# A change to a kernel

A Trainium2 kernel in raw Bass. Each change is traced through the code before it is run; then its result is given, and at the end why.

## The inputs

From the reference program:

~~~python
kernel_name = 'mk_conv_attn_hybrid_d2_conv_nchw256_r4_a270c8'
~~~

The reference program's inputs, by name, type and shape:

~~~text
x: float32 [4, 64, 16, 16]
L0_conv_ln2d_w: float32 [64]
L0_conv_ln2d_b: float32 [64]
L0_conv_inproj_w: float32 [64, 64]
L0_conv_inproj_b: float32 [64]
L0_conv_dw2d_w: float32 [64, 3, 3]
L0_conv_dw2d_b: float32 [64]
L0_conv_ssm_ln_w: float32 [64]
L0_conv_ssm_ln_b: float32 [64]
L0_conv_ssm_in_w: float32 [256, 64]
L0_conv_ssm_in_b: float32 [256]
L0_conv_ssm_dw_w: float32 [128, 3]
L0_conv_ssm_dw_b: float32 [128]
L0_conv_ssm_out_w: float32 [64, 128]
L0_conv_ssm_out_b: float32 [64]
L0_conv_outproj_w: float32 [64, 64]
L0_conv_outproj_b: float32 [64]
L1_attn_W_qkv: float32 [192, 64]
L1_attn_b_qkv: float32 [192]
L1_attn_kln_w: float32 [16, 1, 4]
L1_attn_kln_b: float32 [16, 1, 4]
L1_attn_vln_w: float32 [16, 1, 4]
L1_attn_vln_b: float32 [16, 1, 4]
L1_attn_W_proj: float32 [64, 64]
L1_attn_b_proj: float32 [64]
L1_ffn_Wg: float32 [64, 8]
L1_ffn_bg: float32 [8]
L1_ffn_W1: float32 [8, 64, 256]
L1_ffn_b1: float32 [8, 256]
L1_ffn_W2: float32 [8, 256, 64]
L1_ffn_b2: float32 [8, 64]
~~~

## The kernel

This version passes the check below. Parts that the changes do not touch are left out, as marked.

~~~python
from contextlib import ExitStack
import concourse.bass as bass
from concourse import mybir
F32 = mybir.dt.float32
F32R = mybir.dt.float32r
BF16 = mybir.dt.bfloat16
I32 = mybir.dt.int32
ALU = mybir.AluOpType
ACT = mybir.ActivationFunctionType
AX = mybir.AxisListType
LN_EPS_CONV = 1e-6
LN_EPS_TOKEN = 1e-5
STD_EPS_HEAD = 1e-5
TINY_VARIANCE = 1e-19
CLAMP = 1e4
# ... lines 16 to 19 left out
 V_OUT_B, V_Q_B, V_PROJ_B, V_KLN_W, V_KLN_B, V_SSM_DW) = range(16)
# ... lines 21 to 23 left out
def conv_attention_moe(nc: bass.Bass, a: dict, shapes: dict, out: bass.AP):
    B, C, H, W = shapes["x"]
    L = H * W
    P = 128
    PAIRS = B // 2
    T = L // P
    HID = shapes["L0_conv_ssm_in_w"][0] // 2
    HEADS, _, HC = shapes["L1_attn_kln_w"]
    E, _, FH = shapes["L1_ffn_W1"]
# ... lines 33 to 38 left out
    with ExitStack() as ctx:
        def sb(name, shape, dt=F32):
            return ctx.enter_context(nc.sbuf_tensor(name, shape, dt))
# ... lines 42 to 45 left out
        psT = ps("psT", [P, PAIRS, 512])
        psM = ps("psM", [P, PAIRS, 512])
        psA = ps("psA", [P, PAIRS, 512])
        psB = ps("psB", [P, PAIRS, 512])
# ... lines 50 to 62 left out
        proj_w = late[:, 4 * P:5 * P]
        outproj_dup = late[:, 5 * P:5 * P + C]
        kv_bias = late[:, 5 * P + C:7 * P + C]
        vln_w = late[:, 7 * P + C:8 * P + C]
        vln_b = late[:, 8 * P + C:9 * P + C]
        v_end = 9 * P + C
        gate_w = late[:, v_end:v_end + E]
        gate_b = late[:, v_end + E:v_end + 2 * E]
        warm = sb("warm", [P, P], BF16)
# ... lines 72 to 86 stand in the diff
        rev8 = sb("rev8", [P, E])
        center = sb("center", [P, P])
        mean_of = sb("mean_of", [P, P])
# ... lines 90 to 95 left out
        sout_w = sb("sout_w", [P, 3, P])
        sout_b = sb("sout_b", [P, 1])
# ... lines 98 to 105 stand in the diff
        mv = sb("mv", [P, PAIRS, 4, 2])
        cen_sq = sb("cen_sq", [P, PAIRS, L])
# ... lines 108 to 113 left out
        norm_d = sb("norm_d", [P, PAIRS, 2 * T, 2, C])
# ... lines 115 to 126 left out
        xa_c = sb("xa_c", [P, PAIRS, L])
        x1_xa = sb("x1_xa", [P, PAIRS, L])
        kv_sq = sb("kv_sq", [P, PAIRS, T, 2 * P])
        ss = sb("ss", [P, PAIRS, T * 4 * HEADS])
        ss_ln = sb("ss_ln", [P, PAIRS, T * 4 * HEADS])
# ... lines 132 to 146 stand in the diff
        xl = sb("xl", [P, PAIRS, 2 * L], F32R)
        lg = sb("lg", [P, PAIRS, 4, E])
# ... lines 149 to 164 left out
        gates_t = sb("gates_t", [P, PAIRS, T, 2, E])
# ... lines 166 to 170 left out
        part_sum = sb("part_sum", [P, 2, L])
        fin = sb("fin", [P, PAIRS, L])
# ... lines 173 to 184 stand in the diff
        Q = {n: [sem(f"{n}_{h}") for h in range(PAIRS)] for n in pair_names}
        def per_q(ap):
            return ap.rearrange("p (q l) -> p q l", q=2)
        def cols(i, n=1):
            return vec[:, i:i + n]
        def hidden_bank(c):
            return (psA, psB)[c % 2][:, c // 2 % 2, :]
        def copies_bank(h):
            return (psM, psT)[h][:, h, :]
# ... lines 194 to 197 left out
        def _(sp):
# ... lines 199 to 201 left out
            sp.dma_start(late[:, :], a["late"]).then_inc(S["late_in"], 16)
# ... lines 203 to 221 left out
        def _(pool):
            def identity():
                nc.gpsimd.memset(ident[:, :], 0.0).then_inc(S["ident0"], 1)
                pool.wait_ge(S["ident0"], 1)
                nc.gpsimd.affine_select(out=ident[:, :], in_=ident[:, :], compare_op=ALU.not_equal, fill=1.0, base=0,
                                        pattern=[[-1, P]], channel_multiplier=1).then_inc(S["ident_ok"], 1)
# ... lines 228 to 231 left out
            def borders_less_bias():
                pool.wait_ge(S["in_b_ok"], 1)
                pool.wait_ge(S["zeros_ok"], 1)
                for edge in (zpad[:, :, 0:H + 2:H + 1, :], zpad[:, :, 1:H + 1, 0:W + 2:W + 1]):
                    nc.gpsimd.tensor_scalar(edge, edge, in_b[:, 0:1], -1.0, ALU.add, ALU.mult).then_inc(S["border_ok"], 1)
            def ones_everywhere():
                nc.gpsimd.memset(ones[:, :], 1.0).then_inc(S["ones_ok"], 1)
# ... lines 239 to 245 stand in the diff
                               allow_small_or_imprecise_dtypes=True).then_inc(S["rev_ok"], 1)
            def mask_of_heads():
                hm = head_mask[:, :].rearrange("p (g d) -> p g d", d=HC)
                nc.gpsimd.memset(head_mask[:, :], 1.0 / L).then_inc(S["mask0"], 1)
                pool.wait_ge(S["mask0"], 1)
                nc.gpsimd.affine_select(out=hm, in_=hm, compare_op=ALU.is_ge, fill=0.0, base=0,
                                        pattern=[[-HC, P // HC], [0, HC]], channel_multiplier=1)\
                    .then_inc(S["mask1"], 1)
                pool.wait_ge(S["mask1"], 1)
                nc.gpsimd.affine_select(out=hm, in_=hm, compare_op=ALU.is_ge, fill=0.0, base=HC - 1,
                                        pattern=[[HC, P // HC], [0, HC]], channel_multiplier=-1)\
                    .then_inc(S["mask_ok"], 1)
            def ssm_out_weights():
                pool.wait_ge(S["early_in"], 16)
                pool.wait_ge(S["ssm_in"], 16)
                for tap, (fwd, bwd) in enumerate(((0, 2), (1, 1), (2, 0))):
                    for d, k in enumerate((fwd, bwd)):
                        nc.gpsimd.tensor_scalar(sout_w[:, tap, d * C:(d + 1) * C], sout_raw[:, d * C:(d + 1) * C],
                                                cols(V_SSM_DW + k), None, ALU.mult).then_inc(S["sout_w_ok"], 1)
            def wrap_columns(h):
                pool.wait_ge(S["u_ok"], 2 * h + 2)
                pool.wait_ge(S["zeros_ok"], 3)
                nc.gpsimd.tensor_copy(u_sb[:, h, :, 1:W], u_sb[:, h, :, L:L + W - 1]).then_inc(S["u_left"], 1)
                nc.gpsimd.tensor_copy(u_sb[:, h, :, L + W:L + 2 * W - 1],
                                      u_sb[:, h, :, W + 1:2 * W]).then_inc(S["u_right"], 1)
                pool.wait_ge(S["u_right"], h + 1)
# ... lines 272 to 281 left out
            def attention_residual(h):
                pool.wait_ge(S["x1_ok"], h + 1)
                pool.wait_ge(Q["c_norm"][h], 2)
                nc.gpsimd.tensor_tensor(x1_xa[:, h, :], x1[:, h, :], xa_c[:, h, :], ALU.add).then_inc(S["x1xa_ok"], 1)
                pool.wait_ge(S["x1xa_ok"], h + 1)
            def token_rsqrt(h):
                pool.wait_ge(Q["t2_mv"][h], 1)
                pool.wait_ge(S["half_ok"], 1)
                nc.gpsimd.tensor_scalar(var_eps[:, h, :], mv[:, h, :, 1], LN_EPS_TOKEN, None, ALU.add)\
                    .then_inc(S["vare_ok"], 1)
                pool.wait_ge(S["vare_ok"], h + 1)
                nc.gpsimd.tensor_tensor(rstd4[:, h, :], var_eps[:, h, :], minus_half[:, :], ALU.pow)\
                    .then_inc(Q["t2_rstd"][h], 1)
            def accumulate(i):
                h = i // (E // 2)
                pool.wait_ge(S["prod_ok"], 2 * i + 2)
                if i % (E // 2) == 0:
                    pool.wait_ge(S["t2_ok"], h + 1)
                    nc.gpsimd.tensor_tensor(acc[:, h, 0, :], t2[:, h, :], prod[:, 0, :], ALU.add).then_inc(S["acc_ok"], 1)
                    nc.gpsimd.tensor_copy(acc[:, h, 1, :], prod[:, 1, :]).then_inc(S["acc_ok"], 1)
                else:
                    pool.wait_ge(S["acc_ok"], 2 * i)
                    nc.gpsimd.tensor_tensor(acc[:, h, :, :], acc[:, h, :, :], prod[:, 2 * i % 4:2 * i % 4 + 2, :],
                                            ALU.add).then_inc(S["acc_ok"], 2)
# ... lines 306 to 308 left out
            zero_borders()
            borders_less_bias()
# ... lines 311 to 316 stand in the diff
            ones_beside_values()
            bad_dirs(1, 0)
# ... lines 319 to 334 left out
        def _(act):
            act.dma_start(early[:, :], a["early"]).then_inc(S["early_in"], 16)
            nc.scalar.preload_act_table_set("natural_log_exp_and_others")
            def center_squares(n, h):
                act.wait_ge(Q["cen_ps"][h], n + 1)
                nc.scalar.activation(cen_sq[:, h, :], psT[:, h, 0:L], ACT.Square).then_inc(Q["sq_ok"][h], 1)
            def rsqrt(n, h, eps):
                act.wait_ge(Q["var_ps"][h], n + 1)
                nc.scalar.activation(lnv[:, h, :], psT[:, h, L:2 * L], ACT.Ln, bias=eps).then_inc(Q["t_lnv"][h], 1)
# ... lines 344 to 360 left out
            def ssm_weights():
                act.wait_ge(S["ssm_in"], 16)
                act.wait_ge(S["early_in"], 16)
                nc.scalar.activation(ssm_w[:, :, :, :].rearrange("p g q o -> p (g q) o"), ssm_in[:, 0:4, :], ACT.Copy,
                                     scale=cols(V_LN1_W)).then_inc(S["ssm_w_ok"], 1)
            def ssm_biases():
# ... lines 367 to 369 left out
                nc.scalar.activation(ssm_b[:, 1:2], psB[:, 1, 1:2], ACT.Identity, bias=cols(V_SSM_G_B))\
# ... lines 371 to 373 left out
                nc.scalar.activation(sout_b0[:, :], psB[:, 1, 2:3], ACT.Identity, bias=cols(V_SSM_OUT_B))\
# ... lines 375 to 377 left out
                nc.scalar.mul(out_b[:, :], cols(V_OUT_B), 1.0 / CLAMP).then_inc(S["out_b_ok"], 1)
            def ssm_gate(h, q):
                act.wait_ge(S["ag_ps"], 2 * h + q + 1)
                act.wait_ge(S["ssm_nb_ok"], 1)
                nc.scalar.activation(gate_s[:, h, q, :], (psA, psB)[q][:, h, L:2 * L], ACT.Exp, bias=ssm_nb[:, :],
                                     scale=-1.0).then_inc(S["expg_ok"], 1)
                act.wait_ge(S["expg_ok"], 2 * h + q + 1)
                nc.scalar.activation(gate_s[:, h, q, :], gate_s[:, h, q, :], ACT.Ln, bias=1.0).then_inc(S["lng_ok"], 1)
                act.wait_ge(S["lng_ok"], 2 * h + q + 1)
                nc.scalar.activation(gate_s[:, h, q, :], gate_s[:, h, q, :], ACT.Exp, scale=-1.0)\
                    .then_inc(S["sig_ok"], 1)
            def w1_high(i):
                act.wait_ge(S["w1_in"], 16)
                nc.scalar.copy(w1_hl[:, 2 * i:2 * i + 2, :], w1_nat[:, 2 * i:2 * i + 2, :]).then_inc(S["w1h_ok"], 1)
            def gate_high():
                act.wait_ge(S["late_in"], 16)
# ... lines 394 to 400 stand in the diff
                nc.scalar.activation(dirs_sign[:, h, k, :], bank, ACT.Sign, bias=sout_b[:, 0:1],
                                     scale=1.0 / CLAMP).then_inc(S["dsign_ok"], 1)
            def conv_out(h):
                act.wait_ge(S["out_ps"], h + 1)
                act.wait_ge(S["out_b_ok"], 1)
                nc.scalar.activation(o_sb[:, h, :], psM[:, h, 0:L], ACT.Identity, bias=out_b[:, 0:1],
                                     scale=1.0 / CLAMP).then_inc(S["o_ok"], 1)
# ... lines 408 to 414 stand in the diff
                act.wait_ge(S["ss_ok"], 2 * h + 2)
                nc.scalar.activation(ss_ln[:, h, :], ss[:, h, :], ACT.Ln, scale=1.0 / (HC - 1),
                                     bias=TINY_VARIANCE).then_inc(S["ssln_ok"], 1)
                act.wait_ge(S["ssln_ok"], h + 1)
                nc.scalar.activation(std[:, h, :], ss_ln[:, h, :], ACT.Exp, scale=0.5).then_inc(S["std_ok"], 1)
                act.wait_ge(S["std_ok"], h + 1)
# ... lines 421 to 426 stand in the diff
            def query_out(h):
                act.wait_ge(S["query_ps"], h + 1)
                nc.scalar.activation(query[:, h, :], psM[:, h, L:2 * L], ACT.Identity, bias=cols(V_Q_B))\
                             .then_inc(S["query_ok"], 1)
            def proj_gelu(h):
                act.wait_ge(S["p_ps"], h + 1)
                nc.scalar.activation(gelu_p[:, h, :], psM[:, h, 0:L], ACT.Gelu, bias=cols(V_PROJ_B))\
                             .then_inc(S["gelu_ok"], 1)
            def token_high(h):
                act.wait_ge(S["xdup_ps"], h + 1)
                nc.scalar.copy(xh[:, h, :], copies_bank(h)).then_inc(S["xh_ok"], 1)
            def hidden_gelu(n):
# ... lines 439 to 441 left out
                nc.scalar.activation(hs[:, n % RING, :], hidden_bank(n), ACT.Gelu,
                                     bias=cols(V_B1 + n % (E * CK))).then_inc(S["h_ok"], 1)
            def gate_tanh(h):
                act.wait_ge(S["ld_ok"], h + 1)
                nc.scalar.activation(th[:, h, :, :], ld[:, h, :, :], ACT.Tanh, scale=0.5).then_inc(S["th_ok"], 1)
# ... lines 447 to 470 left out
            w1_high(0)
            w1_high(1)
# ... lines 473 to 478 stand in the diff
            center_squares(2, 0)
            rsqrt(2, 0, LN_EPS_TOKEN)
# ... lines 481 to 487 left out
            query_out(0)
            w1_high(2)
# ... lines 490 to 495 stand in the diff
            nc.scalar.preload_act_table_set("gelu_and_others")
            query_out(1)
            token_high(0)
            hidden_gelu(0)
# ... lines 500 to 505 stand in the diff
            hidden_gelu(6)
            hidden_gelu(7)
# ... lines 508 to 535 left out
        def _(pe):
# ... lines 537 to 582 left out
            def convolution(h, first, last):
                if first == 0:
                    pe.wait_ge(S["z_ok"], h + 1)
                    pe.wait_ge(S["border_ok"], 2)
                for i in range(first, last):
                    dy, dx = divmod(PE_TAPS[i], 3)
                    pe.wait_ge(S["diag_ok"], i + 1)
                    m = nc.tensor.matmul(psA[:, h, 0:L].rearrange("p (y x) -> p y x", x=W), conv_diag[:, i, :],
                                         zpad[:, h, dy:dy + H, dx:dx + W], start=(i == 0), stop=(i == len(PE_TAPS) - 1))
                if last == len(PE_TAPS):
                    m.then_inc(S["conv_ps"], 1)
            def ssm_products(h):
                pe.wait_ge(Q["c_norm"][h], 1)
# ... lines 596 to 598 left out
                for g in (1, 0):
                    for q, bank in enumerate((psA, psB)):
                        rows = slice(q * C, (q + 1) * C)
                        m = nc.tensor.matmul(bank[:, h, g * L:(g + 1) * L], ssm_w[rows, g, q, :], norm_c[rows, h, :],
                                             start=True, stop=True)
                        if g == 0:
                            m.then_inc(S["ag_ps"], 1)
            def raster(h, q):
                pe.wait_ge(S["sout_w_ok"], 6)
                pe.wait_ge(S["zeros_ok"], 3)
                pe.wait_ge(S["u_ok"], 2 * h + q + 1)
                bank = psA[:, h, q * L:(q + 1) * L]
# ... lines 611 to 618 stand in the diff
                nc.tensor.matmul(bank, sout_w[:, 1, :], u_sb[:, h, :, W:W + L], start=True, stop=False)
                pe.wait_ge(S["u_left"], h + 1)
# ... lines 621 to 632 stand in the diff
                pe.wait_ge(S["dclean_ok"], 2 * h + k + 1)
                for q in range(2):
                    m = nc.tensor.matmul(psM[q * C:(q + 1) * C, h, 0:L], outproj_q[:, :],
# ... lines 636 to 638 left out
            def keys_values(h, t):
                bank = (psA, psB)[t]
                pe.wait_ge(S["kvb_part"], 7)
# ... lines 642 to 660 stand in the diff
                nc.tensor.transpose(psM[:, 1, L:L + P], q_w, ident[:, :]).then_inc(S["qwT_ps"], 1)
            def query_product(h):
                pe.wait_ge(Q["c_norm"][h], 2)
# ... lines 664 to 677 stand in the diff
                    for q in range(2):
                        src = norm_d[:, h, q * T + t, :, :].rearrange("p a c -> p (a c)")
                        m = nc.tensor.transpose(copies_bank(h)[:, (q * T + t) * P:(q * T + t + 1) * P], src, ident[:, :])
                m.then_inc(S["xdup_ps"], 1)
            def logits(h):
                pe.wait_ge(S["xh_ok"], h + 1)
                pe.wait_ge(S["xl_ok"], h + 1)
                pe.wait_ge(S["gatel_ok"], 1)
                for g in range(4):
                    for x_part in (xh, xl):
                        m = nc.tensor.matmul(psT[:, h, E * g:E * (g + 1)], x_part[:, h, g * P:(g + 1) * P], gate_hl[:, :],
                                             start=(x_part is xh), stop=(x_part is xl))
                m.then_inc(S["lg_ps"], 1)
            def hidden(n):
                h, e = divmod(n, E)
# ... lines 693 to 699 stand in the diff
                    c = CK * n + k
                    if c >= 4:
# ... lines 702 to 705 left out
            def output(n):
                bank, c0 = output_slot(n)
                if n == 0:
                    pe.wait_ge(S["w2_in"], 16)
                if n in (0, 2):
                    pe.wait_ge(S["gelu_ok"], n // 2 + 1)
                if n >= 4 and (n % 2 == 0 or n == 15):
                    pe.wait_ge(S["prod_ok"], 14 if n == 15 else n - 2)
                for k in range(CK):
                    s = CK * n + k
                    pe.wait_ge(S["h_ok"], s + 1)
                    for q in range(2):
                        m = nc.tensor.matmul(psM[q * C:(q + 1) * C, bank, c0:c0 + L], w2_sb[:, s % (E * CK), :],
                                             hs[:, s % RING, q * L:(q + 1) * L], start=(k == 0), stop=(k == CK - 1))
                m.then_inc(S["e_ps"], 1)
            def gate_rows(h):
                pe.wait_ge(S["gates_ok"], h + 1)
# ... lines 723 to 725 left out
                m.then_inc(S["rows_ps"], 1)
# ... lines 727 to 746 left out
            keep_clock(3, psB[:, 0, :])
            ssm_products(0)
            ssm_products(1)
            keep_clock(2, psT[:, 1, :])
            raster(0, 0)
            raster(0, 1)
# ... lines 753 to 758 stand in the diff
            column(1)
            centered(2, 0, x1)
            keep_clock(5, psT[:, 1, :])
            variance(2, 0)
            outproj_y(1)
            outproj(1, 0)
# ... lines 765 to 770 stand in the diff
            centered(2, 1, x1)
            keep_clock(2, psM[:, 1, :])
            variance(2, 1)
            keep_clock(5, psM[:, 1, :])
# ... lines 775 to 782 stand in the diff
            keep_clock(8, psB[:, 0, :])
# ... lines 784 to 790 stand in the diff
            hidden(2)
            logits(0)
# ... lines 793 to 827 left out
        def _(dve):
# ... lines 829 to 866 left out
            def normalised_copies(h):
                dve.wait_ge(Q["t2_rstd"][h], 1)
                for g in range(4):
                    t, q = divmod(g, 2)
                    src = psT[:, h, g * C:(g + 1) * C].unsqueeze(1).to_broadcast([P, 2, C])
# ... lines 872 to 876 left out
            def conv_tap(i, h):
# ... lines 878 to 881 left out
                if i == 0:
                    dve.wait_ge(S["early_in"], 16)
                    dve.wait_ge(S["z_ok"], h + 1)
                    dve.wait_ge(S["border_ok"], 2)
                    dve.wait_ge(S["convb_ok"], 1)
                    nc.vector.tensor_scalar(y, z, w, conv_b[:, :], ALU.mult, ALU.add).then_inc(Q["taps"][h], 1)
                else:
                    dve.wait_ge(Q["taps"][h], i)
                    nc.vector.scalar_tensor_tensor(out=y, in0=z, scalar=w, in1=y, op0=ALU.mult, op1=ALU.add)\
                        .then_inc(Q["taps"][h], 1)
            def conv_sum(h):
                dve.wait_ge(Q["taps"][h], len(dve_taps))
                dve.wait_ge(S["conv_ps"], h + 1)
                nc.vector.tensor_tensor(y_sb[:, h, :], psA[:, h, 0:L], y_sb[:, h, :], ALU.add).then_inc(S["y_ok"], 1)
            by_head = kvT.rearrange("p (h d) -> p h d", d=HC)
            by_head_b = kv_bias.rearrange("p (h d) -> p h d", d=HC)
            def weight_sums():
                dve.wait_ge(S["late_in"], 16)
                nc.vector.tensor_scalar(outproj_q[:, :], outproj_dup, 0.25 * CLAMP, None, ALU.mult)\
                             .then_inc(S["outq_ok"], 1)
                nc.vector.tensor_reduce(kv_gsum[:, :], by_head, AX.X, ALU.add).then_inc(S["kvg_ok"], 1)
                nc.vector.tensor_reduce(kv_bsum[:, :], by_head_b, AX.X, ALU.add).then_inc(S["kvbg_ok"], 1)
            def gated_u(h, q):
                dve.wait_ge(S["ag_ps"], 2 * h + q + 1)
                dve.wait_ge(S["ssm_b_ok"], 2)
                dve.wait_ge(S["sig_ok"], 2 * h + q + 1)
                nc.vector.scalar_tensor_tensor(out=u_sb[:, h, q, W:W + L], in0=(psA, psB)[q][:, h, 0:L],
                                               scalar=ssm_b[:, 0:1], in1=gate_s[:, h, q, :], op0=ALU.add,
# ... lines 910 to 926 stand in the diff
                    nc.vector.tensor_tensor(kv_br[r:r + 32, :], kv_b[r:r + 32, :], kv_b3[r:r + 32, :], ALU.subtract)\
                        .then_inc(S["kvb_part"], 1)
                dve.wait_ge(S["kvb_part"], 3)
                for r in (32, 64):
                    nc.vector.tensor_copy(kv_b3[r:r + 32, :], kv_br[r:r + 32, :]).then_inc(S["kvb_part"], 1)
                dve.wait_ge(S["kvb_part"], 5)
                nc.vector.tensor_tensor(kv_br[64:96, :], kv_br[64:96, :], kv_b3[64:96, :], ALU.subtract)\
# ... lines 934 to 949 stand in the diff
                                        ALU.subtract).then_inc(S["gatel_ok"], 1)
            def w1_low(i):
                dve.wait_ge(S["w1h_ok"], i + 1)
                rows, experts = slice(C, P), slice(2 * i, 2 * i + 2)
                nc.vector.tensor_tensor(w1_hl[rows, experts, :], w1_nat[rows, experts, :],
                                        w1_hl[rows, experts, :].bitcast(F32), ALU.subtract).then_inc(S["w1l_ok"], 1)
            def clean_dirs(h, k):
                dve.wait_ge(S["dirs_ok"], 2 * h + k + 1)
                dve.wait_ge(S["dsign_ok"], 2 * h + k + 1)
# ... lines 959 to 974 left out
            def residual(h):
                dve.wait_ge(S["oclean_ok"], h + 1)
                dve.wait_ge(Q["x_in"][h], 16)
                nc.vector.scalar_tensor_tensor(out=x1[:, h, :], in0=o_sb[:, h, :], scalar=CLAMP, in1=x_sb[:, h, :],
                                               op0=ALU.mult, op1=ALU.add).then_inc(S["x1_ok"], 1)
            def square_sums(h, t):
                dve.wait_ge(S["kvsq_ok"], 2 * h + t + 1)
                per_head = 4 * HEADS
                nc.vector.tensor_reduce(ss[:, h, t * per_head:(t + 1) * per_head],
# ... lines 984 to 1013 stand in the diff
                nc.vector.tensor_tensor(t2[:, h, :], gelu_p[:, h, :], x1_xa[:, h, :], ALU.add).then_inc(S["t2_ok"], 1)
            def token_low(h):
                dve.wait_ge(S["xh_ok"], h + 1)
                nc.vector.tensor_tensor(xl[:, h, :], copies_bank(h), xh[:, h, :].bitcast(F32), ALU.subtract)\
                    .then_inc(S["xl_ok"], 1)
# ... lines 1019 to 1023 left out
            def over_e(ap):
                return ap.unsqueeze(2).to_broadcast([P, 4, E])
            rev = rev8[:, :].unsqueeze(1).to_broadcast([P, 4, E])
            def largest(h):
                dve.wait_ge(S["lg_ps"], h + 1)
                dve.wait_ge(S["rev_ok"], 1)
                chain(h, nc.vector.tensor_tensor(lg[:, h], psT[:, h, 0:4 * E].rearrange("p (g e) -> p g e", e=E),
                                                 gate_b.unsqueeze(1).to_broadcast([P, 4, E]), ALU.add))
                chain(h, nc.vector.tensor_reduce(m1[:, h], lg[:, h], AX.X, ALU.max))
                chain(h, nc.vector.tensor_tensor(eq1[:, h], lg[:, h], over_e(m1[:, h]), ALU.is_equal))
                chain(h, nc.vector.tensor_tensor(pr1[:, h], eq1[:, h], rev, ALU.mult))
# ... lines 1035 to 1040 left out
                nc.vector.tensor_tensor(m12[:, h], m1[:, h], m2[:, h], ALU.add).then_inc(S["m12_ok"], 1)
# ... lines 1042 to 1059 left out
            def gated(n):
                h, e = divmod(n, E)
                bank, c0 = output_slot(n)
# ... lines 1063 to 1084 left out
            def last_sum():
                dve.wait_ge(S["psum_ok"], 2)
                dve.wait_ge(S["prod_ok"], 16)
                nc.vector.tensor_tensor(fin[:, 1, :], part_sum[:, 1, :], prod[:, 3, :], ALU.add).then_inc(S["fin_ok"], 1)
# ... lines 1089 to 1106 left out
            normalise(1, 1, norm_c)
            kv_weights()
            gated_u(0, 0)
# ... lines 1110 to 1118 stand in the diff
            clean_out(0)
            residual(0)
            clean_dirs(1, 1)
            w1_low(0)
            normalise(2, 0, xa_c)
# ... lines 1124 to 1126 left out
            square_sums(0, 1)
            kv_scaled(0, 0)
            kv_scaled(0, 1)
# ... lines 1130 to 1136 stand in the diff
            stats(0)
            kv_scaled(1, 0)
            kv_scaled(1, 1)
# ... lines 1140 to 1146 stand in the diff
            largest(0)
            second(0)
# ... lines 1149 to 1176 left out
def lay_out(inputs):
# ... lines 1178 to 1185 left out
    heads, _, hc = v["L1_attn_kln_w"].shape
# ... lines 1187 to 1238 left out
~~~

## The check

Each version is built for the chip and then run in the instruction-level simulator with its race detector on. The run must end, and the outputs must be finite and agree with the reference within bounds. A version can fail by a data race, a semaphore race, a deadlock, NaN or inf, wrong values, a read of memory that it has not written, or a refusal by the build. The simulator fills memory that was never written with NaN and refuses most reads of bytes that still belong to an earlier tile.

## Change 1, to the kernel above

~~~diff
--- before.py
+++ after.py
@@ -72,15 +72,12 @@
         ident = sb("ident", [P, P])
         ones = sb("ones", [P, P])
         share = sb("share", [3 * 32, P], BF16)
-        kv_b3 = sb("kv_b3", [3 * 32, 2 * P], BF16)
-        kv_br = sb("kv_br", [3 * 32, 2 * P])
+        kv_b3 = sb("kv_b3", [3 * 32, 3 * P], BF16)
+        kv_br = sb("kv_br", [3 * 32, 3 * P])
         head_mask = sb("head_mask", [P, P])
         conv_diag = sb("conv_diag", [P, len(PE_TAPS), P])
-        ln_kv = sb("ln_kv", [P, P])
-        ln_v = sb("ln_v", [P, P])
-        ln_vb = sb("ln_vb", [P, P])
-        ln_kbv = sb("ln_kbv", [P, P])
-        kln_bL = sb("kln_bL", [P, 1])
+        kln_diag = sb("kln_diag", [P, 2, P])
+        kln_rows = sb("kln_rows", [P, 2, P])
         out_b = sb("out_b", [P, 1])
         sout_b0 = sb("sout_b0", [P, 1])
         minus_half = sb("minus_half", [P, 4])
@@ -98,8 +95,8 @@
         outproj_q = sb("outproj_q", [P, C])
         kv_gsum = sb("kv_gsum", [P, 4 * HEADS])
         kv_bsum = sb("kv_bsum", [P, 4 * HEADS])
-        kv_w = sb("kv_w", [P, 2 * P])
-        kv_b = sb("kv_b", [P, 2 * P])
+        kv_w = sb("kv_w", [P, 3 * P])
+        kv_b = sb("kv_b", [P, 3 * P])
         w1_hl = sb("w1_hl", [P, E, FH], F32R)
         gate_hl = sb("gate_hl", [P, E], F32R)
         st = sb("st", [P, PAIRS, 4, 6])
@@ -132,15 +129,12 @@
         std = sb("std", [P, PAIRS, T * 4 * HEADS])
         std_ln = sb("std_ln", [P, PAIRS, T * 4 * HEADS])
         rinv = sb("rinv", [P, PAIRS, T * 4 * HEADS])
-        kv_n = sb("kv_n", [P, PAIRS, T, 2 * P + 1])
-        k_sum = sb("k_sum", [P, PAIRS, 1])
+        kv_n = sb("kv_n", [P, PAIRS, T, 2, P + 1])
         heads1 = sb("heads1", [P, PAIRS, P])
-        heads2 = sb("heads2", [P, PAIRS, P])
-        heads3 = sb("heads3", [P, PAIRS, P])
         heads = sb("heads", [P, PAIRS, P])
         q_wT = sb("q_wT", [P, P])
         query = sb("query", [P, PAIRS, L])
-        ret = sb("ret", [P, PAIRS, L])
+        heads_proj = sb("heads_proj", [P, PAIRS, P])
         gelu_p = sb("gelu_p", [P, PAIRS, L])
         t2 = sb("t2", [P, PAIRS, L])
         xh = sb("xh", [P, PAIRS, 2 * L], F32R)
@@ -173,12 +167,12 @@
         names = """early_in ssm_in late_in w1_in w2_in
             warm_ok mean_ok center_ok zw_ps z_w_ok ident0 ident_ok zeros_ok border_ok tapsum_ok convb_ok mask0 mask1 mask_ok ones_ok row_ok rev_ok kvb_part half_ok
             in_w_ok inb_ps in_b_ok diag_ok ssm_w_ok ssmb_ps ssm_b_ok ssm_nb_ok sout_w_ok sout_b0_ok sout_b_ok
-            out_b_ok outq_ok kvg_ok kvw_ok qwT_ps qwT_ok kvbg_ok kvb_ok lnv_ok lnkv_ok w1h_ok w1l_ok gateh_ok gatel_ok
+            out_b_ok outq_ok kvg_ok kvw_ok qwT_ps qwT_ok kvbg_ok kvb_ok vvw_ok klnd_ok kln_ps kln_ok w1h_ok w1l_ok gateh_ok gatel_ok
             h_ps h_ok e_ps prod_ok acc_ok psum_ok fin_ok out_done""".split()
-        once_per_pair = """vare_ok z_ps z_ok conv_ps y_ok ag_ps expg_ok lng_ok sig_ok u_ok u_left u_right dirs_ps dirs_ok dsign_ok
+        once_per_pair = """vare_ok z_ps z_ok conv_ps y_ok ag_ps expg_ok lng_ok sig_ok u_ok u_left u_right rast_ps col_ps dirs_ok dsign_ok
             dbad_ok dlim_ok dclean_ok out_ps o_ok osign_ok obad_ok olim_ok oclean_ok x1_ok x1xa_ok kv_ps
-            kvsq_ok ss_ok ssln_ok std_ok stdln_ok rinv_ok kvn_ok heads_ps ksum_ok h1_ok h2_ok h3_ok heads_ok
-            query_ps query_ok ret_ps ret_ok p_ps gelu_ok t2_ok xdup_ps xh_ok xl_ok lg_ps m12_ok ld_ok th_ok gates_ok rows_ps
+            kvsq_ok ss_ok ssln_ok std_ok stdln_ok rinv_ok kvn_ok heads_ps h1_ok heads_ok hp_ps hp_ok
+            query_ps query_ok p_ps gelu_ok t2_ok xdup_ps xh_ok xl_ok lg_ps m12_ok ld_ok th_ok gates_ok rows_ps
             rows_ok""".split()
         pair_names = "x_in cen_ps sq_ok var_ps t_lnv t_rstd c_norm t2T_ps t2_stats t2_mv t2_rstd t2_norm taps gate_chain rows_out wbc_in0 wbc_in1 wbc_in2 wbc_in3".split()
         S = {n: sem(n) for n in names + once_per_pair}
@@ -239,7 +233,12 @@
             def share_of_rows():
                 nc.gpsimd.memset(share[:, :], 1.0 / 32).then_inc(S["row_ok"], 1)
             def ones_beside_values():
-                nc.gpsimd.memset(kv_n[:, :, :, 2 * P:2 * P + 1], 1.0).then_inc(S["ones_ok"], 1)
+                nc.gpsimd.memset(kv_n[:, :, :, 0, P:P + 1], 1.0).then_inc(S["ones_ok"], 1)
+            def value_weights():
+                pool.wait_ge(S["kvw_ok"], 1)
+                nc.gpsimd.tensor_tensor(kv_w[:, 2 * P:3 * P], kv_w[:, P:2 * P], vln_w, ALU.mult).then_inc(S["vvw_ok"], 1)
+                pool.wait_ge(S["kvb_ok"], 1)
+                nc.gpsimd.tensor_tensor(kv_b[:, 2 * P:3 * P], kv_b[:, P:2 * P], vln_w, ALU.mult).then_inc(S["vvw_ok"], 1)
             def small_constants():
                 nc.gpsimd.memset(minus_half[:, :], -0.5).then_inc(S["half_ok"], 1)
                 nc.gpsimd.iota(rev8[:, :], pattern=[[-1, E]], base=E, channel_multiplier=0,
@@ -311,6 +310,7 @@
             mask_of_heads()
             ssm_out_weights()
             wrap_columns(0)
+            value_weights()
             bad_dirs(0, 0)
             bad_dirs(0, 1)
             wrap_columns(1)
@@ -394,7 +394,10 @@
                 nc.scalar.copy(gate_hl[:, :], gate_w).then_inc(S["gateh_ok"], 1)
             def ssm_out(h, k):
                 bank = (psA, psB)[k][:, h, :]
-                act.wait_ge(S["dirs_ps"], 2 * h + k + 1)
+                if k == 0:
+                    act.wait_ge(S["rast_ps"], 2 * h + 2)
+                else:
+                    act.wait_ge(S["col_ps"], h + 1)
                 act.wait_ge(S["sout_b_ok"], 1)
                 nc.scalar.activation(dirs[:, h, k, :], bank, ACT.Identity, bias=sout_b[:, 0:1],
                                      scale=1.0 / CLAMP).then_inc(S["dirs_ok"], 1)
@@ -408,7 +411,7 @@
                 nc.scalar.activation(o_sign[:, h, :], psM[:, h, 0:L], ACT.Sign, bias=out_b[:, 0:1],
                                      scale=1.0 / CLAMP).then_inc(S["osign_ok"], 1)
             def squares(h, t):
-                act.wait_ge(S["kv_ps"], 2 * h + t + 1)
+                act.wait_ge(S["kv_ps"], 4 * h + 2 * t + 1)
                 nc.scalar.activation(kv_sq[:, h, t, :], (psA, psB)[t][:, h, 0:2 * P], ACT.Square)\
                              .then_inc(S["kvsq_ok"], 1)
             def head_rstd(h):
@@ -421,6 +424,14 @@
                 nc.scalar.activation(std_ln[:, h, :], std[:, h, :], ACT.Ln, bias=STD_EPS_HEAD).then_inc(S["stdln_ok"], 1)
                 act.wait_ge(S["stdln_ok"], h + 1)
                 nc.scalar.activation(rinv[:, h, :], std_ln[:, h, :], ACT.Exp, scale=-1.0).then_inc(S["rinv_ok"], 1)
+            def key_norm_diagonals():
+                act.wait_ge(S["early_in"], 16)
+                act.wait_ge(S["ident_ok"], 1)
+                nc.scalar.activation(kln_diag[:, 0, :], ident[:, :], ACT.Copy, scale=cols(V_KLN_W)).then_inc(S["klnd_ok"], 1)
+                nc.scalar.activation(kln_diag[:, 1, :], ident[:, :], ACT.Copy, scale=cols(V_KLN_B)).then_inc(S["klnd_ok"], 1)
+            def heads_with_projection(h):
+                act.wait_ge(S["hp_ps"], h + 1)
+                nc.scalar.copy(heads_proj[:, h, :], psT[:, h, L:L + P]).then_inc(S["hp_ok"], 1)
             def query_weights():
                 act.wait_ge(S["qwT_ps"], 1)
                 nc.scalar.copy(q_wT[:, :], psM[:, 1, L:L + P]).then_inc(S["qwT_ok"], 1)
@@ -473,6 +484,7 @@
             ssm_out(0, 0)
             ssm_out(0, 1)
             ssm_out(1, 0)
+            key_norm_diagonals()
             query_weights()
             conv_out(0)
             ssm_out(1, 1)
@@ -490,6 +502,7 @@
             w1_high(3)
             squares(1, 0)
             squares(1, 1)
+            heads_with_projection(0)
             proj_gelu(0)
             nc.scalar.preload_act_table_set("natural_log_exp_and_others")
             head_rstd(1)
@@ -500,6 +513,7 @@
             hidden_gelu(1)
             hidden_gelu(2)
             hidden_gelu(3)
+            heads_with_projection(1)
             proj_gelu(1)
             hidden_gelu(4)
             hidden_gelu(5)
@@ -611,8 +625,7 @@
                 nc.tensor.matmul(bank, sout_w[:, 1, :], u_sb[:, h, q, W:W + L], start=True, stop=False)
                 nc.tensor.matmul(bank[:, 1:L], sout_w[:, 0, :], u_sb[:, h, q, W:W + L - 1], start=False, stop=False)
                 m = nc.tensor.matmul(bank[:, 0:L - 1], sout_w[:, 2, :], u_sb[:, h, q, W + 1:W + L], start=False, stop=True)
-                if q == 1:
-                    m.then_inc(S["dirs_ps"], 1)
+                m.then_inc(S["rast_ps"], 1)
             def column(h):
                 pe.wait_ge(S["u_ok"], 2 * h + 2)
                 bank = per_q(psB[:, h, :])
@@ -621,12 +634,13 @@
                 nc.tensor.matmul(bank, sout_w[:, 0, :], u_sb[:, h, :, 0:L], start=False, stop=False)
                 pe.wait_ge(S["u_right"], h + 1)
                 nc.tensor.matmul(bank, sout_w[:, 2, :], u_sb[:, h, :, 2 * W:2 * W + L], start=False,
-                                 stop=True).then_inc(S["dirs_ps"], 1)
+                                 stop=True).then_inc(S["col_ps"], 1)
             def outproj_y(h):
                 pe.wait_ge(S["late_in"], 16)
                 pe.wait_ge(S["y_ok"], h + 1)
                 if h == 1:
                     pe.wait_ge(S["qwT_ok"], 1)
+                    pe.wait_ge(S["kln_ok"], 1)
                 nc.tensor.matmul(psM[:, h, 0:L], outproj_w, y_sb[:, h, :], start=True, stop=False)
             def outproj(h, k):
                 pe.wait_ge(S["outq_ok"], 1)
@@ -642,19 +656,28 @@
                 pe.wait_ge(S["row_ok"], 1)
                 pe.wait_ge(Q["c_norm"][h], 2)
                 pe.wait_ge(S["kvw_ok"], 1)
+                pe.wait_ge(S["vvw_ok"], 2)
                 pe.wait_ge(S["dsign_ok"], 2 * h + t + 1)
-                nc.tensor.matmul(bank[:, h, 0:2 * P], share[:, :], kv_b3[:, :], start=True, stop=False)
-                nc.tensor.matmul(bank[:, h, 0:2 * P], xa_c[:, h, t * P:(t + 1) * P], kv_w[:, :],
-                                 start=False, stop=True).then_inc(S["kv_ps"], 1)
+                for c0, c1 in ((0, 2 * P), (2 * P, 3 * P)):
+                    nc.tensor.matmul(bank[:, h, c0:c1], share[:, :], kv_b3[:, c0:c1], start=True, stop=False)
+                    nc.tensor.matmul(bank[:, h, c0:c1], xa_c[:, h, t * P:(t + 1) * P], kv_w[:, c0:c1],
+                                     start=False, stop=True).then_inc(S["kv_ps"], 1)
             def head_products(h):
                 pe.wait_ge(S["ones_ok"], 2)
+                pe.wait_ge(S["late_in"], 16)
                 for t in range(T):
                     pe.wait_ge(S["kvn_ok"], 2 * h + t + 1)
-                    nc.tensor.matmul(psA[:, h, L:L + P + 1], kv_n[:, h, t, 0:P], kv_n[:, h, t, P:2 * P + 1],
-                                     start=(t == 0), stop=(t == T - 1))
-                    m = nc.tensor.matmul(psT[:, h, 0:P], ones[:, :], kv_n[:, h, t, P:2 * P],
-                                         start=(t == 0), stop=(t == T - 1))
+                    nc.tensor.matmul(psT[:, h, 0:P + 1], kv_n[:, h, t, 1, 0:P], kv_n[:, h, t, 0, :],
+                                     start=(t == 0), stop=False)
+                    m = nc.tensor.matmul(psT[:, h, 0:P + 1], vln_b, kv_n[:, h, t, 0, :],
+                                         start=False, stop=(t == T - 1))
                 m.then_inc(S["heads_ps"], 1)
+            def key_norm_rows():
+                pe.wait_ge(S["klnd_ok"], 2)
+                pe.wait_ge(S["mask_ok"], 1)
+                pe.wait_ge(S["qwT_ok"], 1)
+                nc.tensor.matmul(psM[:, 1, L:2 * L], head_mask[:, :], kln_diag[:, :, :].rearrange("p a d -> p (a d)"),
+                                 start=True, stop=True).then_inc(S["kln_ps"], 1)
             def query_transpose():
                 pe.wait_ge(S["late_in"], 16)
                 pe.wait_ge(S["ident_ok"], 1)
@@ -664,14 +687,18 @@
                 pe.wait_ge(S["qwT_ok"], 1)
                 nc.tensor.matmul(psM[:, h, L:2 * L], q_wT[:, :], xa_c[:, h, :], start=True, stop=True)\
                              .then_inc(S["query_ps"], 1)
-            def retrieval(h):
+            def projection_of_input(h):
+                pe.wait_ge(Q["c_norm"][h], 2)
+                pe.wait_ge(S["late_in"], 16)
+                nc.tensor.matmul(psM[:, h, 0:L], proj_w, xa_c[:, h, :], start=True, stop=False)
+            def projected_heads(h):
                 pe.wait_ge(S["heads_ok"], h + 1)
+                nc.tensor.matmul(psT[:, h, L:L + P], heads[:, h, :], proj_w, start=True, stop=True).then_inc(S["hp_ps"], 1)
+            def projection(h):
+                pe.wait_ge(S["hp_ok"], h + 1)
                 pe.wait_ge(S["query_ok"], h + 1)
-                nc.tensor.matmul(psA[:, h, 0:L], heads[:, h, :], query[:, h, :], start=True, stop=True)\
-                             .then_inc(S["ret_ps"], 1)
-            def projection(h):
-                pe.wait_ge(S["ret_ok"], h + 1)
-                nc.tensor.matmul(psM[:, h, 0:L], proj_w, ret[:, h, :], start=True, stop=True).then_inc(S["p_ps"], 1)
+                nc.tensor.matmul(psM[:, h, 0:L], heads_proj[:, h, :], query[:, h, :], start=False, stop=True)\
+                             .then_inc(S["p_ps"], 1)
             def token_copies(h):
                 for t in range(T):
                     pe.wait_ge(Q["t2_norm"][h], t + 1 if h == 0 else T)
@@ -693,7 +720,7 @@
                 if h == 0 and e % 2 == 0:
                     pe.wait_ge(S["w1l_ok"], e // 2 + 1)
                 if n <= 1:
-                    pe.wait_ge(S["ret_ok"], n + 1)
+                    pe.wait_ge(S["kvn_ok"], 2 * n + 2)
                     pe.wait_ge(S["dsign_ok"], 2 * n + 2)
                 pe.wait_ge(S["xl_ok"], h + 1)
                 for k in range(CK):
@@ -753,6 +780,7 @@
             column(0)
             raster(1, 0)
             raster(1, 1)
+            key_norm_rows()
             outproj_y(0)
             outproj(0, 0)
             outproj(0, 1)
@@ -765,6 +793,7 @@
             outproj(1, 1)
             keep_clock(1, psT[:, 1, :])
             query_product(0)
+            projection_of_input(0)
             keys_values(0, 0)
             keys_values(0, 1)
             keep_clock(2, psT[:, 1, :])
@@ -775,8 +804,9 @@
             head_products(0)
             keys_values(1, 0)
             keys_values(1, 1)
-            retrieval(0)
+            projected_heads(0)
             query_product(1)
+            projection_of_input(1)
             projection(0)
             keep_clock(4, psB[:, 0, :])
             t2_to_tokens(0)
@@ -784,7 +814,7 @@
             head_products(1)
             token_copies(0)
             keep_clock(4, psB[:, 0, :])
-            retrieval(1)
+            projected_heads(1)
             hidden(0)
             hidden(1)
             projection(1)
@@ -910,17 +940,18 @@
                                                op1=ALU.mult).then_inc(S["u_ok"], 1)
             def kv_weights():
                 dve.wait_ge(S["kvg_ok"], 1)
-                nc.vector.scalar_tensor_tensor(out=kv_w[:, :].rearrange("p (h d) -> p h d", d=HC),
+                nc.vector.scalar_tensor_tensor(out=kv_w[:, 0:2 * P].rearrange("p (h d) -> p h d", d=HC),
                                                in0=kv_gsum[:, :].unsqueeze(2).to_broadcast([P, 4 * HEADS, HC]),
                                                scalar=-1.0 / HC, in1=by_head, op0=ALU.mult, op1=ALU.add)\
                                                             .then_inc(S["kvw_ok"], 1)
                 dve.wait_ge(S["kvbg_ok"], 1)
-                nc.vector.scalar_tensor_tensor(out=kv_b[:, :].rearrange("p (h d) -> p h d", d=HC),
+                nc.vector.scalar_tensor_tensor(out=kv_b[:, 0:2 * P].rearrange("p (h d) -> p h d", d=HC),
                                                in0=kv_bsum[:, :].unsqueeze(2).to_broadcast([P, 4 * HEADS, HC]),
                                                scalar=-1.0 / HC, in1=by_head_b, op0=ALU.mult, op1=ALU.add)\
                                                             .then_inc(S["kvb_ok"], 1)
             def kv_bias_parts():
                 dve.wait_ge(S["kvb_ok"], 1)
+                dve.wait_ge(S["vvw_ok"], 2)
                 nc.vector.tensor_copy(kv_b3[:, :], kv_b[0:96, :]).then_inc(S["kvb_part"], 1)
                 dve.wait_ge(S["kvb_part"], 1)
                 for r in (32, 64):
@@ -934,16 +965,10 @@
                     .then_inc(S["kvb_part"], 1)
                 dve.wait_ge(S["kvb_part"], 6)
                 nc.vector.tensor_copy(kv_b3[64:96, :], kv_br[64:96, :]).then_inc(S["kvb_part"], 1)
-            def ln_weights():
-                dve.wait_ge(S["mask_ok"], 1)
-                dve.wait_ge(S["late_in"], 16)
-                dve.wait_ge(S["early_in"], 16)
-                nc.vector.tensor_tensor(ln_v[:, :], head_mask[:, :], vln_w, ALU.mult).then_inc(S["lnv_ok"], 1)
-                nc.vector.tensor_tensor(ln_vb[:, :], head_mask[:, :], vln_b, ALU.mult).then_inc(S["lnkv_ok"], 1)
-                nc.vector.tensor_scalar(kln_bL[:, :], cols(V_KLN_B), float(L), None, ALU.mult).then_inc(S["lnkv_ok"], 1)
-                dve.wait_ge(S["lnv_ok"], 1)
-                nc.vector.tensor_scalar(ln_kv[:, :], ln_v[:, :], cols(V_KLN_W), None, ALU.mult).then_inc(S["lnkv_ok"], 1)
-                nc.vector.tensor_scalar(ln_kbv[:, :], ln_v[:, :], cols(V_KLN_B), None, ALU.mult).then_inc(S["lnkv_ok"], 1)
+            def key_norm_copy():
+                dve.wait_ge(S["kln_ps"], 1)
+                nc.vector.tensor_copy(kln_rows[:, :, :].rearrange("p a d -> p (a d)"), psM[:, 1, L:2 * L])\
+                    .then_inc(S["kln_ok"], 1)
             def gate_low():
                 dve.wait_ge(S["gateh_ok"], 1)
                 nc.vector.tensor_tensor(gate_hl[C:P, :], gate_w[C:P, :], gate_hl[C:P, :].bitcast(F32),
@@ -984,30 +1009,22 @@
                                         kv_sq[:, h, t, :].rearrange("p (h d) -> p h d", d=HC), AX.X, ALU.add)\
                     .then_inc(S["ss_ok"], 1)
             def kv_scaled(h, t):
+                dve.wait_ge(S["kv_ps"], 4 * h + 2 * t + 2)
                 dve.wait_ge(S["rinv_ok"], h + 1)
                 per_head = 4 * HEADS
-                nc.vector.tensor_tensor(kv_n[:, h, t, 0:2 * P].rearrange("p (h d) -> p h d", d=HC),
-                                        (psA, psB)[t][:, h, 0:2 * P].rearrange("p (h d) -> p h d", d=HC),
-                                        rinv[:, h, t * per_head:(t + 1) * per_head].unsqueeze(2)
-                                        .to_broadcast([P, per_head, HC]), ALU.mult).then_inc(S["kvn_ok"], 1)
+                halves = (psA, psB)[t][:, h, :].rearrange("p (a d) -> p a d", a=2)[:, :, 0:P]
+                nc.vector.tensor_tensor(kv_n[:, h, t, :, 0:P].rearrange("p a (h d) -> p a h d", d=HC),
+                                        halves.rearrange("p a (h d) -> p a h d", d=HC),
+                                        rinv[:, h, t * per_head:(t + 1) * per_head]
+                                        .rearrange("p (a h) -> p a h", a=2).unsqueeze(3)
+                                        .to_broadcast([P, 2, per_head // 2, HC]), ALU.mult).then_inc(S["kvn_ok"], 1)
             def head_matrix(h):
                 dve.wait_ge(S["heads_ps"], h + 1)
-                dve.wait_ge(S["lnkv_ok"], 4)
-                nc.vector.tensor_scalar(k_sum[:, h, :], psA[:, h, L + P:L + P + 1], cols(V_KLN_W), kln_bL[:, :], ALU.mult, ALU.add)\
-                    .then_inc(S["ksum_ok"], 1)
-                nc.vector.tensor_tensor(heads1[:, h, :], psA[:, h, L:L + P], ln_kv[:, :], ALU.mult).then_inc(S["h1_ok"], 1)
-                nc.vector.tensor_tensor(heads3[:, h, :], psT[:, h, 0:P], ln_kbv[:, :], ALU.mult).then_inc(S["h3_ok"], 1)
-                dve.wait_ge(S["ksum_ok"], h + 1)
+                dve.wait_ge(S["kln_ok"], 1)
+                nc.vector.tensor_tensor(heads1[:, h, :], psT[:, h, 0:P], kln_rows[:, 0, :], ALU.mult).then_inc(S["h1_ok"], 1)
                 dve.wait_ge(S["h1_ok"], h + 1)
-                nc.vector.scalar_tensor_tensor(out=heads2[:, h, :], in0=ln_vb[:, :], scalar=k_sum[:, h, :],
-                                               in1=heads1[:, h, :], op0=ALU.mult, op1=ALU.add).then_inc(S["h2_ok"], 1)
-                dve.wait_ge(S["h2_ok"], h + 1)
-                dve.wait_ge(S["h3_ok"], h + 1)
-                nc.vector.tensor_tensor(heads[:, h, :], heads2[:, h, :], heads3[:, h, :], ALU.add)\
-                             .then_inc(S["heads_ok"], 1)
-            def with_query_input(h):
-                dve.wait_ge(S["ret_ps"], h + 1)
-                nc.vector.tensor_tensor(ret[:, h, :], psA[:, h, 0:L], xa_c[:, h, :], ALU.add).then_inc(S["ret_ok"], 1)
+                nc.vector.scalar_tensor_tensor(out=heads[:, h, :], in0=kln_rows[:, 1, :], scalar=psT[:, h, P:P + 1],
+                                               in1=heads1[:, h, :], op0=ALU.mult, op1=ALU.add).then_inc(S["heads_ok"], 1)
             def tokens_after_attention(h):
                 dve.wait_ge(S["gelu_ok"], h + 1)
                 dve.wait_ge(S["x1xa_ok"], h + 1)
@@ -1110,9 +1127,9 @@
             gated_u(0, 1)
             gated_u(1, 0)
             gate_low()
-            ln_weights()
             gated_u(1, 1)
             kv_bias_parts()
+            key_norm_copy()
             clean_dirs(0, 0)
             clean_dirs(0, 1)
             clean_dirs(1, 0)
@@ -1130,7 +1147,6 @@
             normalise(2, 1, xa_c)
             head_matrix(0)
             w1_low(1)
-            with_query_input(0)
             square_sums(1, 0)
             square_sums(1, 1)
             tokens_after_attention(0)
@@ -1140,7 +1156,6 @@
             normalised_copies(0)
             head_matrix(1)
             token_low(0)
-            with_query_input(1)
             w1_low(2)
             w1_low(3)
             tokens_after_attention(1)
~~~

### Trace

1. The diff in order.
   - Buffers: `kv_b3`, `kv_br`, `kv_w` and `kv_b` grow to 3P columns. The four `ln_*` tiles, `kln_bL`, `k_sum`, `heads2`, `heads3` and `ret` go. `kln_diag`, `kln_rows` and `heads_proj` come, and `kv_n` becomes [P, PAIRS, T, 2, P+1].
   - Semaphores: `vvw_ok klnd_ok kln_ps kln_ok rast_ps col_ps hp_ps hp_ok` replace `lnv_ok lnkv_ok dirs_ps ksum_ok h2_ok h3_ok ret_ps ret_ok`.
   - Pool: the ones column moves, and `value_weights` runs after `wrap_columns(0)`.
   - ACT: `ssm_out` and `squares` get new waits; `key_norm_diagonals` and `heads_with_projection` are new.
   - PE: `rast_ps`/`col_ps`, two column groups in `keys_values`, new `head_products` in psT, `key_norm_rows` in psM bank 1, an open group in psM[h] 0:L, and a new `hidden` wait.
   - DVE: `kv_weights` slices, a wait in `kv_bias_parts`, `key_norm_copy`, 4-D `kv_scaled`, shorter `head_matrix`, and no `with_query_input`.

2. Space and names. Eight semaphores go and eight come. Per partition, kv tiles add 256+512+512+512 = 1792 B; `kln_*` (2048) matches the `ln_*` tiles; `heads2`, `heads3` and `ret` free 4096 and `heads_proj` takes 1024. The sum shrinks. No printed line uses a removed name.

3. Arithmetic. With L = 256, T = 2, the first matmul gives psT[e, d] = sum of v'[l,e]·k[l,d], since `kv_n[:, h, t, 1, 0:P]` is stationary. Column P gives the sum of v' because the ones sit at `kv_n[:, :, :, 0, P:P + 1]`. The second, with `vln_b` stationary, adds vln_b[e]·k and, over two t, L·vln_b[e]. This needs equal rows of `vln_b`; the old product with `head_mask` used it the same way on every partition. `kln_rows[e,a,d]` is head_mask[d,e] times weight or bias of d, with 1/L inside the mask. `heads[e,d]` is then the transpose of the old matrix. `heads[:, h, :]` stationary against `proj_w` contracts e, and `heads_proj` contracts d with the query. Adding proj_w·xa_c restores the old `ret` term. The values agree.

4. The value scale. `halves` splits 512 columns into a = 2 of 256 and takes 0:128 and 256:384: keys and weighted values. `rinv` viewed as (a h) gives key heads, then value heads. Variances come from columns 0:2P, the unweighted values, as they must. The bias third is kv_b·vln_w, and `kv_b3[:, :]` copies all 384 columns. Output, input and scale each have three free dims, which the 3-D layouts hold.

5. Are the third columns ready? Pool waits `kvw_ok` and `kvb_ok`; `kvw_ok` follows `kvg_ok`, after DVE's `late_in` wait, which also covers `vln_w`. `kv_bias_parts` and `keys_values` wait `vvw_ok` 2, the total. Ready.

6. Can the Pool position deadlock? `wrap_columns(0)` needs `u_ok` 2, from `gated_u(0, 1)`; DVE issues `kv_weights` and all four `gated_u` before it waits `vvw_ok`. The next chain: `key_norm_copy` waits `kln_ps`; PE's `key_norm_rows` follows `raster(1, 1)` and waits `klnd_ok` 2 and `qwT_ok`, both from ACT after `ssm_out(1, 0)`, which needs `rast_ps` 4, incremented by the rasters just before. The `query_transpose` call lies in left-out lines; the printed run from `keep_clock(3, ...)` through `logits(0)` lacks it, and `outproj_y(1)` already needed its result, so it comes earlier. No cycle.

7. `ssm_out` counts: k = 0 waits `rast_ps` 2 then 4, both halves of psA; k = 1 waits `col_ps` 1 then 2. They match the writes.

8. `key_norm_rows` overwrites psM[1] L:2L, where the transposed query weight was; `pe.wait_ge(S["qwT_ok"], 1)` orders that. The later `keep_clock(..., psM[:, 1, :])` follows `outproj_y(1)`, which waits `kln_ok`.

9. Does any start clear the open group from `projection_of_input`? For h = 0, psM bank 0 sees no other matmul before `projection(0)`: psA, psB, psT and psM bank 1 are used. For h = 1, up to `projection(1)`, the writes go to psB, psT and psM bank 0 (`token_copies(0)`) and the hidden banks. The Trainium skill says a first matmul clears only its own bank's bits, so the partial sum survives. In the same bank `query_product` runs before the opening, and its data is kept.

10. Old readers of psM[h] 0:L: `conv_out(h)` precedes the LN squares on ACT, and `c_norm` 2 hangs on those squares. ACT is FIFO and the chain passes semaphores, so the write is ordered.

11. Is the same bank touched by two engines? Yes: `squares` waits only kv_ps 4h+2t+1 (1, 3, 5, 7) while PE may write 2P:3P of that bank, and `query_out` reads L:2L while `projection_of_input` may write 0:L. No bytes overlap. The skill's PSUM page calls such overlap on one bank and quadrant a hardware collision, so this is a real hazard on the chip. Whether the check reports it is bounded by `output`: an odd n such as 5 has no `prod_ok` wait. With two banks of two slots, and n = 0 and 2 guarding the banks, it writes beside output 4 while `gated(4)` may read it, group still open. `output_slot` is left out, but any assignment of four slots makes such a pair. That version passes, so disjoint columns of one bank appear to be accepted. This does not close the hazard fully.

12. psT reuse. `head_products(0)` needs `kvn_ok`, which is later on DVE than `normalise(2, 0, ...)`, the reader of psT[0]. `projected_heads` waits `heads_ok`, after both reads. `projection(h)` waits `hp_ok` before `t2_to_tokens(0)` reuses psT[0]. For h = 1, `hp_ok` 2 precedes the second token copies. The group is contiguous on PE: start only at t = 0, first matmul.

13. Removed waits. `ret_ok` guarded psA in `hidden`; its replacement `kvn_ok` 2 and 4 covers the last DVE readers of both banks for each h, and `rinv` follows `squares`. `kv_scaled` waits 2, 4, 6, 8, so the weighted group has landed. `ones_ok` 2 is kept.

14. ACT order: `heads_with_projection(0)` follows `squares(1, 1)`; PE issues `keys_values(1, *)` before `projected_heads(0)`, and DVE's `head_matrix(0)` precedes `square_sums(1, 0)`. For h = 1, `hidden_gelu(0..3)` precede it and PE issues `hidden(0)` and `hidden(1)` before `projection(1)`, as the old `proj_gelu(1)` already needed. `head_matrix(1)` precedes `token_low(0)` and needs `kvn_ok` 4 through `head_products(1)`. No loop.

15. Operands. The scalar `psT[:, h, P:P + 1]` is a pointer scalar in PSUM with two SBUF tensors starting at partition 0; the skill does not count pointer scalars against the one-PSUM-input limit. Pool touches only SBUF, and a Copy activation with a column scale is used in `ssm_weights` as well.

16. Forecast: values, counts and order hold. The riskiest new access is the same-bank overlap of step 11, with disjoint bytes and the pattern of `output` as its support; if it is refused, the result would be a bank conflict. A pass is the likelier result.

Verdict before the run: it passes the check (chance of passing: 77 in 100).

### Result

The version failed with a data race.

~~~text
PsumBankConflict: PSUM bank conflict (core 0): Activation READ(psA) and the earlier PE WRITE(psA) both use PSUM bank 4, partitions 0-31, and nothing orders them: the earlier instruction is PE instruction #89 and engine Activation is only synchronized with PE instructions through #87.
Prior Instruction I-653 :  PE Matmult out=[dt.float32@psA_set+256:[[1024, 128], [1, 128]]] in=[dt.float32@kv_w_set+256:[[384, 128], [1, 128]], dt.float32@xa_c_set:[[512, 128], [1, 128]]] start_tensor_calc=False stop_tensor_calc=True tile_size=(128, 128) tile_position=(0, 0)  update:S[kv_ps]++1
Current Instruction I-323 : ACT Activation wait:S[kv_ps]>=1 out=[dt.float32@kv_sq_set:[[1024, 128], [1, 256]]] in=[dt.float32@psA_set:[[1024, 128], [1, 256]], 0, 1, 0] func=ActivationFunctionType.Square  update:S[kvsq_ok]++1
~~~

## Trying a fix

Step 11 found this. I-323 in `squares` waits `kv_ps` 1, while I-653 writes `psA` 256:384 and raises it again: PE #89 against #87, bank 4. Here the reader and writer need to be ordered; its other pair, `query_out` beside `projection_of_input` in psM, is not named by the message, and the fix gives it a wait of its own too.

~~~diff
--- before.py
+++ after.py
@@ -412,5 +412,5 @@
                                      scale=1.0 / CLAMP).then_inc(S["osign_ok"], 1)
             def squares(h, t):
-                act.wait_ge(S["kv_ps"], 4 * h + 2 * t + 1)
+                act.wait_ge(S["kv_ps"], 4 * h + 2 * t + 2)
                 nc.scalar.activation(kv_sq[:, h, t, :], (psA, psB)[t][:, h, 0:2 * P], ACT.Square)\
                              .then_inc(S["kvsq_ok"], 1)
@@ -689,4 +689,5 @@
                              .then_inc(S["query_ps"], 1)
             def projection_of_input(h):
+                pe.wait_ge(S["query_ok"], h + 1)
                 pe.wait_ge(Q["c_norm"][h], 2)
                 pe.wait_ge(S["late_in"], 16)
@@ -794,5 +795,4 @@
             keep_clock(1, psT[:, 1, :])
             query_product(0)
-            projection_of_input(0)
             keys_values(0, 0)
             keys_values(0, 1)
@@ -807,5 +807,5 @@
             projected_heads(0)
             query_product(1)
-            projection_of_input(1)
+            projection_of_input(0)
             projection(0)
             keep_clock(4, psB[:, 0, :])
@@ -818,4 +818,5 @@
             hidden(0)
             hidden(1)
+            projection_of_input(1)
             projection(1)
             hidden(2)
~~~

`squares` now waits 2, 4, 6, 8, after both column groups. `projection_of_input` waits for `query_out` and stands directly before `projection`, which already needed `query_ok`, so the moved wait adds no cycle; left at the old calls it could deadlock. The projection group still starts once and accumulates once. No buffer or count grows. The remaining risk is a further bank overlap or a numeric fault that the first stop hid. Chance of passing: 84 in 100.

The patched version passed the check.

The pass confirms the two mends together: `squares` now waits for both column groups, and `projection_of_input` for `query_out`. The second was never reported or run alone, so its need is not shown; the version was not run on a chip. It is a cure that keeps the whole change, but gives up squaring beside the third column block and issuing `projection_of_input` early. The `query_ok` wait in `projection` is now redundant.

## Why change 1 failed

The rule, from the Trainium skill's PSUM page, goes by bank and 32-partition quadrant, not by bytes: two engines may not use one at the same time, so their accesses must be ordered.

Before the change `keys_values` wrote its bank as one group with one `kv_ps` increment after the last matmul, and `squares` waited for exactly that count. In psM, the old `projection` reached its write of columns 0 to L only through `ret_ok`, behind `retrieval`, which waited `query_ok`.

A run on a chip would be harmed if the accesses overlap in time: that page reports a collision error even for disjoint columns, and colliding readers mostly get wrong data.

The trace in hindsight. Step 11 found the exact pair, with the right waits, and cited the hardware rule, then argued it away: "disjoint columns of one bank appear to be accepted." That rested on `output` running beside `gated`, but the waits of `gated` and the body of `output_slot` are left out, so the claimed overlap was never shown. Step 16 took this over: its forecast that the order holds was false for this pair.

Printed code pointed the other way. `ssm_products` runs `for g in (1, 0)` and increments `ag_ps` only when `g == 0`, so each bank is fully written before ACT reads its columns L to 2L or DVE its columns 0 to L. The earlier `raster` signalled only at `q == 1`.

Step 11's other suspicion, `projection_of_input` beside `query_out`, was not sound, and the message does not name it: before `query_out`, ACT already waits for a matmul that PE issues after that write, in `squares(0, 0)` for h = 0 and in `proj_gelu(0)` for h = 1. The patched version adds a wait for that pair all the same, and had to move the calls: at its old place `projection_of_input(1)` would wait for `query_out(1)`, which ACT issues after `proj_gelu(0)`, and that needs the later `projection(0)`.

To carry over. When a change adds a second matmul group to a PSUM bank, check that each access by another engine to the same quadrants of that bank is ordered against every write of both groups, since disjoint columns do not separate the accesses. Either the reader waits for the last write, as `squares` now does, or the later write waits for the reader, as `projection_of_input` now does. Do not discount that rule by an overlap inferred from waits that are not printed.
